# A change to a kernel

A Trainium2 kernel in raw Bass. Each change is traced through the code before it is run; then its result is given, and at the end why.

## The inputs

The reference program's inputs, by name, type and shape:

~~~text
x: float32 [8, 256, 512]
ctx_2048: float32 [8, 256, 512]
L0_xattn_Wi: float32 [1536, 16]
L0_xattn_bi: float32 [16]
L0_xattn_Wf: float32 [1536, 16]
L0_xattn_bf: float32 [16]
L0_xattn_ln_scale: float32 [512]
L0_ffn_w_gate: float32 [2048, 512]
L0_ffn_w_up: float32 [2048, 512]
L0_ffn_w_down: float32 [512, 2048]
~~~

## The kernel

This version passes the check below. Parts that the changes do not touch are left out, as marked.

~~~python
import concourse.bass as bass
from concourse import mybir
from contextlib import ExitStack
F32 = mybir.dt.float32
BF16 = mybir.dt.bfloat16
I32 = mybir.dt.int32
FP8 = mybir.dt.float8e4
ALU = mybir.AluOpType
ACT = mybir.ActivationFunctionType
AX = mybir.AxisListType
P = 128
B, S, E = 8, 256, 512
NH, DH = 16, 32
HC = E // P
HPC = P // DH
NCH = S // P
INNER = 2048
IC = INNER // P
TILES = B * NCH
MXB = 32
VW = DH + 1
SPLIT = 3
DROW = 32
DCN = 6
GK = 2 * NH
UN = 1024
UB = UN // MXB
XB = NCH * E // MXB
LN_EPS = 1e-5
EPS = 1e-6
NEG = -1e30
D_MAX = 1e18
EXPO = 0x7F800000
W_UNIT = 2.0 ** -4
INV_W = float(252 << 23)
W_SLOPE = 2.0 ** 22 * 0.8125
W_BASE = 2.0 ** 23 * 0.5625 * W_UNIT
W_LOW = -6.0 * W_UNIT
W_HIGH = (2.0 ** 23 * 2.1875 + 6.0) * W_UNIT
INV_A = float((254 - 4) << 23)
ACT_MAX = 7.5 * 2.0 ** -6
W_OUT = 1.0 / (4.0 * W_UNIT)
A_OUT = 16.0
PW = 1024
PC = PW // E
PK = PW // P
PB = PW // MXB
DVE_PRE, DVE_LINKS, FFN_LINKS, POOL_PRE, POOL_LINKS = 4, 17, 6, 2, 6
class Stage:
    def __init__(self, sem, per):
        self.sem, self.per = sem, per
    def at(self, step, k):
        return step * self.per + k + 1
    def two_back(self, step, k):
        first = isinstance(step, int) and step == 0
        return self.at(step, max(k - 1, 0) if first else k - 1)
    def unit(self, w):
        return self.at(w, 1)
    def unit_before(self, w, n):
        return self.at(0, 0) if isinstance(w, int) and w < n else self.at(w, 1 - n)
class Chain:
    def __init__(self, eng, sem, per):
        self.eng, self.sem, self.per = eng, sem, per
        self.base = self.k = self.before = 0
    def link(self, ins):
        self.tag(ins)
        self.wait()
    def tag(self, ins):
        self.k += 1
        ins.then_inc(self.sem, 1)
    def wait(self):
        self.eng.wait_ge(self.sem, self.base + self.k)
    def enter(self, rounds):
        if self.k:
            self.before, self.k = self.k, 0
        self.base = rounds * self.per + self.before
    def again(self):
        assert self.k == self.per, self.k
        self.k = 0
    def leave(self, rounds):
        self.base, self.k = self.before + rounds * self.per, 0
def kernel_body(nc, x, ctx_in, wi, bi, wf, bf, ln_scale, w_gate, w_up, w_down,
# ... lines 83 to 92 left out
    with ExitStack() as st:
        def sb(name, shape, dt=F32):
            return st.enter_context(nc.sbuf_tensor(name, shape, dt))
        def sem(name):
            return st.enter_context(nc.semaphore(name))
        def stage(name, per=1):
            stages.append(Stage(sem(name), per))
            return stages[-1]
        x1_dram = nc.dram_tensor("x1_scratch", [TILES, P, E], F32, kind="Internal").ap()
        gs_dram = nc.dram_tensor("gate_split_scratch", [2 * SPLIT, P, S], BF16, kind="Internal").ap()
        g5_dram = nc.dram_tensor("gate_carry_scratch", [P, P], F32, kind="Internal").ap()
# ... lines 104 to 118 left out
        def early_part(i):
            return early[:, i * NCH * E:(i + 1) * NCH * E].rearrange("p (c e) -> p c e", c=NCH)
# ... lines 121 to 141 left out
        DC = [sb(f"DC{n}", [P, HC * P]) for n in range(DCN)]
# ... lines 143 to 168 left out
        wm = sb("wm", [P, UN])
        wq = [sb(f"wq{u}", [P, UN], BF16) for u in range(2)]
        wam = [sb(f"wam{u}", [P, UB]) for u in range(2)]
        ws4 = [sb(f"ws4{u}", [P, UB]) for u in range(2)]
        winv = [sb(f"winv{u}", [P, UB]) for u in range(2)]
        pam = sb("pam", [P, PB])
        ps4 = [sb(f"ps4{u}", [P, PB]) for u in range(2)]
        pinv = sb("pinv", [P, PB])
        def spent(i):
            return kTa[:, i, :, :].rearrange("p a b -> p (a b)")
# ... lines 179 to 189 left out
        psA = st.enter_context(nc.psum_tensor("psA", [P, HPC, 512], F32))
        psB = [st.enter_context(nc.psum_tensor(f"psB{i}", [P, 512], F32)) for i in range(2)]
        psC = [st.enter_context(nc.psum_tensor(f"psC{i}", [P, 512], F32)) for i in range(2)]
# ... lines 193 to 228 left out
        y_ready = stage("y_ready")
        pow_ready = stage("pow_ready")
        m_ready = stage("m_ready")
        wn_ready = stage("wn_ready")
        wq_ready = stage("wq_ready")
        wT_mm = stage("wT_mm")
        wT_ev = stage("wT_ev")
# ... lines 236 to 280 left out
        block = st.enter_context(nc.Block())
        def blocks(ap):
            return ap.rearrange("p (a b) -> p a b", b=MXB)
        def spread(ap, n, width=MXB):
            return ap.unsqueeze(2).broadcast_to([P, n, width])
        def settle(eng):
            eng.sem_inc(waits_carried, 1)
        def pipeline(chain, eng, step):
            step(0, 0, 0, True, False)
            with eng.Fori(0, B // 2 - 1) as i:
                for q in range(2):
                    if chain and q == 0:
                        chain.enter(i)
                    step(2 * i + q + 1, 1 - q, i + q, False, False)
                if chain:
                    chain.again()
            if chain:
                chain.leave(B // 2 - 1)
            step(B - 1, 1, B // 2 - 1, False, True)
# ... lines 300 to 313 left out
        def after(p, n):
            return 1 - p, n + p
        @block.sync
        def _(sp):
# ... lines 318 to 322 left out
            def load_x(b, p):
                sp.dma_start(xt[p], x_v[b]).then_inc(x_ld[p], 16)
            def load_c(b, p):
                sp.dma_start(ct[p], ctx_v[b]).then_inc(c_ld[p], 16)
            def load_w(src, p, parts):
                dst = wraw[p][:, :].rearrange("p (t h) -> p t h", t=parts)
                sp.dma_start(dst, src).then_inc(w_ld[p], 16)
# ... lines 330 to 340 left out
            def pre_turn(b, p, n):
                sp.wait_ge(tr_done.sem, tr_done.at(b, 1))
                settle(sp)
                load_x(b + 2, p)
                sp.wait_ge(tr_done.sem, tr_done.at(b, 2))
                settle(sp)
                load_c(b + 2, p)
                sp.wait_ge(y_ready.sem, y_ready.unit(b))
                settle(sp)
                load_w(wd_v[b + 2], p, HC)
            with sp.Fori(0, B // 2 - 1) as i:
                for q in range(2):
                    pre_turn(2 * i + q, q, i)
            def load_gate(b):
                load_w(wg_v[b], 0, 2)
            def load_up(b):
                load_w(wu_v[b], 1, 2)
            def load_ctc(b):
                sp.dma_start(ctc[:, :], ctx_v[b][:, 0, :]).then_inc(ctc_ld, 16)
            def load_xr(b):
                sp.dma_start(xr, x_v[b]).then_inc(xr_ld, 16)
# ... lines 362 to 372 left out
            def load_carry(b):
                for j in range(HPC):
                    src = g5_dram[bass.ts(HPC * b + j, HC), :].rearrange("i t -> (i t)").unsqueeze(0)
                    sp.dma_start(g5b[DH * j:DH * (j + 1), :, :].rearrange("p i t -> p (i t)"),
                                 src.broadcast_to([DH, HC * P])).then_inc(g5b_ld, 16)
            sp.wait_ge(y_ready.sem, y_ready.unit(B - 2))
            load_gate(0)
            sp.wait_ge(y_ready.sem, y_ready.unit(B - 1))
            load_up(0)
            load_ctc(0)
            sp.wait_ge(y_ready.sem, y_ready.unit(B))
            load_gate(1)
            sp.wait_ge(split_ready, 1)
# ... lines 386 to 389 left out
            sp.wait_ge(tables_ready, 2)
            sp.wait_ge(gs_st, 16)
            sp.wait_ge(g5_st, 16)
            load_decay(0, 0)
            load_carry(0)
            sp.wait_ge(y_ready.sem, y_ready.unit(B + 1))
            load_up(1)
            sp.wait_ge(tr_done.sem, tr_done.at(B - 1, 2))
            load_xr(0)
            def store_x1(b):
                sp.wait_ge(x1_ready.sem, x1_ready.at(b, 1))
                settle(sp)
                sp.dma_start(x1_dram[bass.ts(b, NCH)].rearrange("c p e -> p c e"), x1).then_inc(x1_st, 16)
            def turn(b, p, first, weights):
                sp.wait_ge(d_mm.sem, d_mm.at(b, 1))
                settle(sp)
                load_decay(b + 1, 1 - p)
                sp.wait_ge(qs_ready.sem, qs_ready.at(b, 1))
                settle(sp)
                load_carry(b + 1)
                sp.wait_ge(state_mm.sem, state_mm.at(b, 1))
                settle(sp)
                load_ctc(b + 1)
                if weights:
                    sp.wait_ge(y_ready.sem, y_ready.unit(2 * b + B + 2))
                    settle(sp)
                    load_gate(b + 2)
                if not first:
                    store_x1(b - 1)
                    load_xr(b)
                if weights:
                    sp.wait_ge(y_ready.sem, y_ready.unit(2 * b + B + 3))
                    settle(sp)
                    load_up(b + 2)
            turn(0, 0, True, True)
            with sp.Fori(0, B // 2 - 2) as i:
                for q in range(2):
                    turn(2 * i + q + 1, 1 - q, False, True)
            turn(B - 3, 1, False, True)
            turn(B - 2, 0, False, False)
            store_x1(B - 2)
            load_xr(B - 1)
            store_x1(B - 1)
            sp.wait_ge(x1_st, 16 * B + 16)
            sp.wait_ge(inter_done.sem, inter_done.at(B - 1, 1))
            def load_x1(t, p):
                sp.dma_start(x1r[p], x1_dram[t]).then_inc(x1_ld[p], 16)
            load_x1(0, 0)
            load_x1(1, 1)
            with sp.Fori(0, TILES // 2 - 1) as i:
                for p in range(2):
                    sp.wait_ge(y_out.sem, y_out.at(2 * i + p, 1))
                    settle(sp)
                    sp.dma_start(out_v[2 * i + p], yo[p]).then_inc(out_st[p], 16)
                    load_x1(2 * i + p + 2, p)
            for p in range(2):
                sp.wait_ge(y_out.sem, y_out.at(TILES - 2 + p, 1))
                sp.dma_start(out_v[TILES - 2 + p], yo[p]).then_inc(out_st[p], 16)
            for p in range(2):
                sp.wait_ge(out_st[p], 16 * TILES // 2 + 16)
        @block.gpsimd
        def _(gp):
            nc.gpsimd.memset(ident[:, :], 0.0).then_inc(pool_init, 1)
            nc.gpsimd.memset(mhalf[:, :], -0.5)
            gp.wait_ge(pool_init, 1)
            nc.gpsimd.affine_select(out=ident[:, :], in_=ident[:, :], compare_op=ALU.not_equal, fill=1.0,
                                    base=0, pattern=[[-1, P]], channel_multiplier=1).then_inc(pool_init, 1)
            gp.wait_ge(pool_init, 2)
            nc.gpsimd.tensor_copy(identb[:, :], ident[:, :]).then_inc(pool_init, 1)
            ch = Chain(gp, pool_pre_step, 2 * POOL_PRE)
            def rsqrt(chain, dst, src, tmp, mean, negmean, bias):
                settle(gp)
                nc.gpsimd.tensor_scalar(negmean, mean, -1.0, 0.0, ALU.mult, ALU.add)
                chain.link(nc.gpsimd.tensor_scalar(tmp, src, 1.0, LN_EPS, ALU.mult, ALU.add))
                chain.link(nc.gpsimd.tensor_tensor(dst, tmp, mhalf[:, 0:NCH], ALU.pow))
                return nc.gpsimd.tensor_tensor(bias, negmean, dst, ALU.mult)
            def x_rsqrt(b):
                gp.wait_ge(mv_ready.sem, mv_ready.at(b, 1))
                gp.wait_ge(qn_ready.sem, qn_ready.at(b, 0))
                rsqrt(ch, rs1[:, :], mv[:, :, 1], rt1[:, :], mv[:, :, 0], nm1[:, :],
                      nb1[:, :]).then_inc(rs_ready.sem, 1)
            def tables():
                gp.wait_ge(dve_init, 1)
                nc.gpsimd.affine_select(out=mask[:, :], in_=mask[:, :], compare_op=ALU.is_ge, fill=NEG,
                                        base=0, pattern=[[1, P]],
                                        channel_multiplier=-1).then_inc(tables_ready, 1)
                done = 0
                for slot in range(2 * NCH):
                    for s in range(SPLIT):
                        if done:
                            gp.wait_ge(hot_step, done)
                        nc.gpsimd.affine_select(out=hot[:, :], in_=hot[:, :], compare_op=ALU.not_equal, fill=1.0,
                                                base=-(DROW * slot + SPLIT + HC * s), pattern=[[-1, HC]],
                                                channel_multiplier=1).then_inc(hot_step, 1)
                        done += 1
                nc.gpsimd.tensor_tensor(cen[:, :], cen[:, :], ident[:, :], ALU.add).then_inc(pool_init, 1)
            def gate_weights():
                gp.wait_ge(const_ld, 16 * 5)
                nc.gpsimd.tensor_tensor(wgt[:, HC:2 * HC, :], wgt[:, HC:2 * HC, :], wgt[:, 2 * HC:3 * HC, :],
                                        ALU.add).then_inc(wgt_ready, 1)
            def pre_step(b, p, n, first, last):
                if not last:
                    x_rsqrt(b + 1)
            x_rsqrt(0)
            tables()
            gate_weights()
            pipeline(ch, gp, pre_step)
            ch = Chain(gp, pool_step, 2 * POOL_LINKS)
            def head_rsqrt(b):
                var, guess, half, root = (sm[:, k] for k in (3, 4, 2, 0))
                gp.wait_ge(he_ready.sem, he_ready.at(b, 1))
                ch.link(nc.gpsimd.tensor_tensor(half, guess, guess, ALU.mult))
                ch.link(nc.gpsimd.tensor_tensor(half, half, var, ALU.mult))
                settle(gp)
                ch.link(nc.gpsimd.tensor_scalar(half, half, -0.5, 1.5, ALU.mult, ALU.add))
                nc.gpsimd.tensor_tensor(root, guess, half, ALU.mult).then_inc(hr_ready.sem, 1)
            def residual(b):
                hn = sq.rearrange("p c h d -> p c (h d)")
                gp.wait_ge(hn_ready.sem, hn_ready.at(b, 1))
                ch.link(nc.gpsimd.tensor_tensor(hn, hn, lns[:, :].unsqueeze(1).broadcast_to([P, NCH, E]), ALU.mult))
                gp.wait_ge(xr_ld, 16 * b + 16)
                gp.wait_ge(x1_st, 16 * b + 16)
                gp.wait_ge(xn_ready.sem, xn_ready.at(b, 0))
                settle(gp)
                nc.gpsimd.tensor_tensor(x1, hn, xr, ALU.add).then_inc(x1_ready.sem, 1)
            def x1_rsqrt(b):
                gp.wait_ge(mv2_ready.sem, mv2_ready.at(b, 1))
                gp.wait_ge(xn_ready.sem, xn_ready.at(b, 0))
                rsqrt(ch, rs2[:, :], mv2[:, :, 1], rt2[:, :], mv2[:, :, 0], nm2[:, :],
                      nb2[:, :]).then_inc(rs2_ready.sem, 1)
            def weigh(b, p):
                gp.wait_ge(gT_ev, 1)
                gp.wait_ge(vp_ready.sem, vp_ready.at(b, 1))
                gp.wait_ge(state_mm.sem, state_mm.at(b, 0))
                settle(gp)
                nc.gpsimd.tensor_tensor(vw[:, :, :].rearrange("p (i j) d -> p i j d", j=HPC),
                                        vp[p][:, 0, :, :].rearrange("p (i j) d -> p i j d", j=HPC),
                                        gT[:, NCH, bass.ts(b, NH)].rearrange("p (j i) -> p i j", i=HC).unsqueeze(3)
                                        .broadcast_to([P, HC, HPC, VW]), ALU.mult).then_inc(vw_ready.sem, 1)
            def carry_q(b, p):
                gp.wait_ge(g5b_ld, 16 * HPC * b + 16 * HPC)
                if not (isinstance(b, int) and b < 2):
                    gp.wait_ge(inter_done.sem, inter_done.at(b, -1))
                settle(gp)
                nc.gpsimd.tensor_tensor(qs[p][:, :, :], qTa[:, b, :, P:S], g5b[:, :, :], ALU.mult).then_inc(qs_ready.sem, 1)
            def back_x(b):
                gp.wait_ge(xc_ready.sem, xc_ready.at(b, 1))
                settle(gp)
                nc.gpsimd.tensor_tensor(blocks(xd[:, :]), blocks(xc[:, :]), spread(xs4[:, :], XB),
                                        ALU.mult).then_inc(xq_ready.sem, 1)
            def step(b, p, n, first, last):
                if not first:
                    head_rsqrt(b - 1)
                if not first:
                    residual(b - 1)
                if not last:
                    carry_q(b + 1, 1 - p)
                if not first:
                    x1_rsqrt(b - 1)
                if not last:
                    weigh(b + 1, 1 - p)
                if not first:
                    back_x(b - 1)
            weigh(0, 0)
            carry_q(0, 0)
            pipeline(ch, gp, step)
            def back_p(t, h):
                gp.wait_ge(q_ready.sem, q_ready.at(t, h + 1))
                gp.wait_ge(pT_mm.sem, pT_mm.two_back(t, h))
                settle(gp)
                nc.gpsimd.tensor_tensor(blocks(pd[h]), blocks(pc[h]),
                                        spread(ps4[h][:, :], PB), ALU.mult).then_inc(pq_ready.sem, 1)
            def add_x1(t, p, n):
                gp.wait_ge(x1_ld[p], 16 * n + 16)
                gp.wait_ge(out_st[p], 16 * n + 16)
                gp.wait_ge(y_ev.sem, y_ev.at(t, 1))
                settle(gp)
                nc.gpsimd.tensor_tensor(yo[p], x1r[p], ya[p], ALU.add).then_inc(y_out.sem, 1)
            head_rsqrt(B - 1)
            residual(B - 1)
            x1_rsqrt(B - 1)
            for h in range(2):
                back_p(0, h)
            back_x(B - 1)
            for h in range(2):
                back_p(1, h)
            add_x1(0, 0, 0)
            with gp.Fori(0, TILES // 2 - 1) as i:
                for p in range(2):
                    for h in range(2):
                        back_p(2 * i + 2 + p, h)
                    add_x1(2 * i + 1 + p, 1 - p, i + p)
            add_x1(TILES - 1, 1, TILES // 2 - 1)
        @block.scalar
        def _(act):
            act.preload_act_table_set("natural_log_exp_and_others")
            def x_norm(b, p):
                act.wait_ge(rs_ready.sem, rs_ready.at(b, 1))
                for c in range(NCH):
                    last = nc.scalar.activation(xt[p][:, c, :], xt[p][:, c, :], ACT.Identity, scale=rs1[:, c:c + 1],
                                                bias=nb1[:, c:c + 1])
                last.then_inc(qn_ready.sem, 1)
            def copy_T(b, k):
                act.wait_ge(tr_done.sem, tr_done.at(b, k + 1))
                for c in range(NCH):
                    last = nc.scalar.activation((qTa, kTa)[k][:, b, :, c * P:(c + 1) * P],
                                                psA[:, 2 * k + c, :].rearrange("p (i t) -> p i t", i=HC), ACT.Copy)
                last.then_inc(tr_ev.sem, 1)
            def round_const(w, p):
                act.wait_ge(pow_ready.sem, pow_ready.unit(w))
                nc.scalar.activation(wm[:, :], wm[:, :], ACT.Identity, scale=W_SLOPE,
                                     bias=wbase[:, 0:1]).then_inc(m_ready.sem, 1)
            def evac_gate_up(w, which, b):
                act.wait_ge(wT_mm.sem, wT_mm.unit(w))
                nc.scalar.activation((WgT, WuT)[which][:, :, bass.ts(b, 2 * P)],
                                     psC[1][:, :].bitcast(BF16).rearrange("p (c t) -> p c t", c=HC),
                                     ACT.Copy).then_inc(wT_ev.sem, 1)
            def evac_down(w, b):
                act.wait_ge(wT_mm.sem, wT_mm.unit(w))
                nc.scalar.activation(WdT[:, bass.ts(b, 2), :].rearrange("p a b -> p (a b)"), psC[1][:, :].bitcast(BF16),
                                     ACT.Copy).then_inc(wT_ev.sem, 1)
            def pre_step(b, p, n, first, last):
                if not last:
                    x_norm(b + 1, 1 - p)
                copy_T(b, 0)
                copy_T(b, 1)
                round_const(b, p)
                if not first:
                    evac_down(b - 1, b - 1)
            act.wait_ge(dve_init, 1)
            x_norm(0, 0)
            pipeline(None, act, pre_step)
            gch = Chain(act, act_gate_step, 0)
            act.wait_ge(gate_mm, 1)
            for k in range(2):
                for c in range(NCH):
                    src = psC[0][:, :].rearrange("p (b c k i j) -> p k c b j i", b=B, c=NCH, k=2, i=HC)[:, k, c]
                    last = nc.scalar.activation(gn[:, k, c, :].rearrange("p (b j i) -> p b j i", b=B, i=HC), src, ACT.Copy)
            last.then_inc(gn_ready, 1)
            evac_down(B - 1, B - 1)
            act.wait_ge(gtr_mm, 1)
# ... lines 631 to 637 left out
            def copy_v(b, p, c):
                act.wait_ge(v_mm.sem, v_mm.at(b, c + 1))
                if c == 0:
                    act.wait_ge(h_done.sem, h_done.at(b - 1, 0) if not isinstance(b, int) or b else h_done.at(0, 0))
                nc.scalar.activation(vp[p][:, c, :, 0:DH], psC[0][:, :].rearrange("p (h d) -> p h d", d=DH),
                                     ACT.Copy).then_inc(vp_ready.sem, 1)
# ... lines 644 to 655 left out
            def head_power(b):
                act.wait_ge(hv_ready.sem, hv_ready.at(b, 1))
                ch.link(nc.scalar.activation(sm[:, 4], sm[:, 3], ACT.Ln))
                nc.scalar.activation(sm[:, 4], sm[:, 4], ACT.Exp, scale=-0.5).then_inc(he_ready.sem, 1)
            def copy_state(b, p):
                if not (isinstance(b, int) and b < 2):
                    act.wait_ge(inter_done.sem, inter_done.at(b, -1))
                act.wait_ge(state_mm.sem, state_mm.at(b, 1))
                nc.scalar.activation(Sst[p][:, :, :].rearrange("p i d -> p (i d)"), psC[0][:, 0:HC * VW],
                                     ACT.Copy, scale=float(DH) ** -0.5).then_inc(state_ev.sem, 1)
            def exps(b, n):
                act.wait_ge(d_mm.sem, d_mm.at(b, n + 1))
                nc.scalar.activation(DC[n % DCN][:, :], psB[n % 2][:, :], ACT.Exp).then_inc(d_exp.sem, 1)
            def copy_h(b, p, c):
                if c == 0 and not (isinstance(b, int) and b < 2):
                    act.wait_ge(hn_ready.sem, hn_ready.at(b, -1))
                if c == 0:
                    act.wait_ge(h_done.sem, h_done.at(b, HPC))
                else:
                    act.wait_ge(inter_done.sem, inter_done.at(b, 1))
                nc.scalar.activation(hf[p][:, c, :, :].rearrange("p (i j) d -> p j i d", j=HPC),
                                     psA[:, :, 0:HC * VW].rearrange("p j (i d) -> p j i d", d=VW),
                                     ACT.Copy).then_inc(h_ev.sem, 1)
            def square(b, p):
                act.wait_ge(h_ev.sem, h_ev.at(b, 2))
                act.wait_ge(x1_ready.sem, x1_ready.at(b, 0))
                nc.scalar.activation(sq, hf[p][:, :, :, 0:DH], ACT.Square).then_inc(sq_ready.sem, 1)
            def x1_norm(b):
                act.wait_ge(rs2_ready.sem, rs2_ready.at(b, 1))
                act.wait_ge(xc_ready.sem, xc_ready.at(b, 0))
                for c in range(NCH):
                    last = nc.scalar.activation(xn[:, c, :], x1[:, c, :], ACT.Identity, scale=rs2[:, c:c + 1],
                                                bias=nb2[:, c:c + 1])
                last.then_inc(xn_ready.sem, 1)
            def evac_xq(b):
                act.wait_ge(xqT_mm.sem, xqT_mm.at(b, 1))
                nc.scalar.activation(spent_b[:, b, 0:NCH * E], psC[1][:, :].bitcast(BF16), ACT.Copy).then_inc(xqT_ev.sem, 1)
# ... lines 693 to 707 left out
                if not first:
                    x1_norm(b - 1)
                copy_h(b, p, 1)
                evac_gate_up(2 * b + B + 1, 1, b)
                if not last:
                    exps(b + 1, 0)
                    exps(b + 1, 1)
                    copy_v(b + 1, 1 - p, 0)
                    exps(b + 1, 2)
                    exps(b + 1, 3)
                square(b, p)
                if not last:
                    round_const(2 * b + B + 3, 1)
            round_const(B + 1, 1)
            for k in range(HPC):
                exps(0, k)
            pipeline2(ch, act, step)
            head_power(B - 1)
            def silu(t, h):
                act.wait_ge(p_ready.sem, p_ready.at(t, h))
                act.wait_ge(gate_done.sem, gate_done.at(t, h + 1))
                nc.scalar.activation(sg, psA[:, 0:PC, :].rearrange("p a b -> p (a b)"), ACT.Silu,
                                     scale=W_OUT * A_OUT).then_inc(silu_done.sem, 1)
            def pT_copy(t, h):
                act.wait_ge(down_done.sem, down_done.two_back(t, h))
                act.wait_ge(pT_mm.sem, pT_mm.at(t, h + 1))
                nc.scalar.activation(pTs[h], psB[h][:, :].bitcast(BF16), ACT.Copy).then_inc(pT_ev.sem, 1)
            def y_copy(t, p):
                act.wait_ge(down_done.sem, down_done.at(t, 2))
                act.wait_ge(y_out.sem, y_out.at(t, 0))
                nc.scalar.activation(ya[p], psC[p][:, :], ACT.Copy,
                                     scale=(W_OUT * A_OUT) ** 2).then_inc(y_ev.sem, 1)
            def tile(t, p):
                for h in range(2):
                    pT_copy(t - 1, h)
                    silu(t, h)
                y_copy(t - 1, p)
            act.preload_act_table_set("silu_and_others")
            silu(0, 0)
            evac_xq(B - 2)
            silu(0, 1)
            x1_norm(B - 1)
            tile(1, 0)
            evac_xq(B - 1)
            with act.Fori(0, TILES // 2 - 1) as i:
                for p in range(2):
                    tile(2 * i + 2 + p, 1 - p)
            for h in range(2):
                pT_copy(TILES - 1, h)
            y_copy(TILES - 1, 1)
        @block.vector
        def _(ve):
            nc.vector.memset(mask[:, :], 0.0)
            nc.vector.memset(hot[:, :], 0.0)
            nc.vector.memset(ones, 1.0)
            nc.vector.memset(wbase[:, :], W_BASE)
            nc.vector.memset(cen[:, :], 0.0).then_inc(dve_gate_step, 1)
            nc.vector.memset(statt[:, :, :], 0.0).then_inc(dve_gate_step, 1)
            ve.wait_ge(dve_gate_step, 2)
            for j in range(HPC):
                nc.vector.memset(cen[DH * j:DH * (j + 1), DH * j:DH * (j + 1)], -1.0 / DH)
            for slot in range(2 * NCH):
                nc.vector.memset(statt[DROW * slot:DROW * slot + SPLIT, :, :], 1.0)
            for p in range(2):
                last = nc.vector.memset(vp[p][:, :, :, DH:VW], 1.0)
            last.then_inc(dve_init, 1)
            ch = Chain(ve, dve_pre_step, 2 * DVE_PRE)
            def reduce_blocks(src, am):
                return nc.vector.tensor_reduce(am, src, AX.X, ALU.max, apply_absolute_value=True)
            def power(am, s4):
                return nc.vector.tensor_scalar(s4.bitcast(I32), am.bitcast(I32), EXPO, None, ALU.bitwise_and)
            def inverse(s4, inv, magic):
                return nc.vector.tensor_scalar(inv.bitcast(I32), s4.bitcast(I32), -1.0, magic, ALU.mult, ALU.add)
            def w_front(w, p, n):
                ve.wait_ge(w_ld[p], 16 * n + 16)
                ch.link(reduce_blocks(blocks(wraw[p][:, :]), wam[p][:, :]))
                ch.link(power(wam[p][:, :], ws4[p][:, :]))
                ch.link(inverse(ws4[p][:, :], winv[p][:, :], INV_W))
                nc.vector.tensor_tensor(blocks(wy[p][:, :]), blocks(wraw[p][:, :]), spread(winv[p][:, :], UB),
                                        ALU.mult).then_inc(y_ready.sem, 1)
            def w_pow(w, p):
                ve.wait_ge(y_ready.sem, y_ready.unit(w))
                nc.vector.tensor_scalar(wm[:, :].bitcast(I32), wy[p][:, :].bitcast(I32), EXPO, None,
                                        ALU.bitwise_and).then_inc(pow_ready.sem, 1)
            def w_round(w, p):
                ve.wait_ge(m_ready.sem, m_ready.unit(w))
                ch.link(nc.vector.scalar_tensor_tensor(out=wy[p][:, :], in0=wy[p][:, :], scalar=W_LOW, in1=wm[:, :],
                                                       op0=ALU.max, op1=ALU.add))
                ve.wait_ge(wT_mm.sem, wT_mm.unit_before(w, 2))
                nc.vector.scalar_tensor_tensor(out=wq[p][:, :], in0=wy[p][:, :], scalar=W_HIGH, in1=wm[:, :],
                                               op0=ALU.min, op1=ALU.subtract).then_inc(wn_ready.sem, 1)
            def w_back(w, p):
                ve.wait_ge(wn_ready.sem, wn_ready.unit(w))
                nc.vector.tensor_tensor(blocks(wq[p][:, :]), blocks(wq[p][:, :]), spread(ws4[p][:, :], UB),
                                        ALU.mult).then_inc(wq_ready.sem, 1)
            def x_stats(b, p, n):
                ve.wait_ge(x_ld[p], 16 * n + 16)
                ve.wait_ge(mv_ready.sem, mv_ready.at(b, 0))
                for c in range(NCH):
                    last = nc.vector.bn_stats(stt[:, c, :], xt[p][:, c, :])
                last.then_inc(st_ready.sem, 1)
                ve.wait_ge(st_ready.sem, st_ready.at(b, 1))
                ve.wait_ge(rs_ready.sem, rs_ready.at(b, 0))
                settle(ve)
                for c in range(NCH):
                    last = nc.vector.bn_aggr(mv[:, c, :], stt[:, c, :])
                last.then_inc(mv_ready.sem, 1)
            def pre_step(b, p, n, first, last):
                if not last:
                    x_stats(b + 1, *after(p, n))
                w_front(b, p, n)
                if not first:
                    w_round(b - 1, 1 - p)
                    w_back(b - 1, 1 - p)
                w_pow(b, p)
            x_stats(0, 0, 0)
            pipeline(ch, ve, pre_step)
            ch = Chain(ve, dve_gate_step, 0)
            ch.k = 2
            w_front(B, 0, B // 2)
            w_round(B - 1, 1)
            w_back(B - 1, 1)
            w_pow(B, 0)
            w_front(B + 1, 1, B // 2)
            ve.wait_ge(hot_step, 2 * NCH * SPLIT)
            nc.vector.tensor_copy(movt[:, :, :].rearrange("p j (i t) -> p j i t", t=P),
                                  hot[:, :].unsqueeze(1).unsqueeze(3).broadcast_to([P, HPC, HC, P])).then_inc(tables_ready, 1)
            ve.wait_ge(ls_ready, 1)
            ch.link(nc.vector.scalar_tensor_tensor(out=f2[:, :], in0=mn[:, :], scalar=-1.0, in1=ab[:, :],
                                                   op0=ALU.mult, op1=ALU.subtract))
            ch.link(nc.vector.tensor_tensor_scan(fc, ones, f2, 0.0, ALU.mult, ALU.add))
            ch.link(nc.vector.tensor_tensor(ga, ig, fc, ALU.subtract))
            ch.link(nc.vector.tensor_tensor_scan(gmx, ga, ga, -3e38, ALU.max, ALU.max))
            nc.vector.tensor_scalar(spl[:, 0, :], gmx, -1.0, None, ALU.mult)
            ch.link(nc.vector.tensor_scalar(ng, gmx, -1.0, None, ALU.mult))
            nc.vector.tensor_tensor(nms, ng, fc, ALU.subtract).then_inc(decay_ready, 1)
            ch.tag(nc.vector.tensor_copy(spl[:, SPLIT, :], ga))
            ch.link(nc.vector.tensor_tensor(f2, ng, spl[:, 0, :], ALU.subtract))
            ch.tag(nc.vector.tensor_tensor(fc, ga, spl[:, SPLIT, :], ALU.subtract))
            ch.link(nc.vector.tensor_copy(spl[:, 1, :], f2))
            ch.tag(nc.vector.tensor_copy(spl[:, SPLIT + 1, :], fc))
            nc.vector.tensor_tensor(spl[:, 2, :], f2, spl[:, 1, :], ALU.subtract)
            ch.wait()
            nc.vector.tensor_tensor(spl[:, SPLIT + 2, :], fc, spl[:, SPLIT + 1, :],
                                    ALU.subtract).then_inc(split_ready, 1)
            w_round(B, 0)
            w_back(B, 0)
            w_pow(B + 1, 1)
            ch = Chain(ve, dve_step, 2 * DVE_LINKS)
            def c_mult(b, n):
                ve.wait_ge(qk_done.sem, qk_done.at(b, n + 1))
                ve.wait_ge(d_exp.sem, d_exp.at(b, n + 1))
                nc.vector.scalar_tensor_tensor(out=DC[n % DCN][:, :], in0=psA[:, n % HPC, :], scalar=float(DH) ** -0.5,
                                               in1=DC[n % DCN][:, :], op0=ALU.mult, op1=ALU.mult).then_inc(c_ready.sem, 1)
            def head_var(b, p):
                n = hf[p][:, :, :, DH]
                ve.wait_ge(h_ev.sem, h_ev.at(b, 2))
                ch.tag(nc.vector.scalar_tensor_tensor(out=sm[:, 0], in0=n, scalar=-1.0, in1=n, op0=ALU.mult, op1=ALU.max))
                ve.wait_ge(sq_ready.sem, sq_ready.at(b, 1))
                ch.wait()
                low = gT[:, 0:NCH, bass.ts(b, NH)].rearrange("p c (j i) -> p c i j", i=HC)
                ch.link(nc.vector.tensor_tensor(sm[:, 1].rearrange("p c (i j) -> p c i j", j=HPC),
                                                sm[:, 0].rearrange("p c (i j) -> p c i j", j=HPC), low, ALU.max))
                ch.link(nc.vector.tensor_scalar(sm[:, 1], sm[:, 1], EPS, D_MAX, ALU.add, ALU.min))
                nc.vector.scalar_tensor_tensor(out=sm[:, 0], in0=sm[:, 1], scalar=EPS, in1=sm[:, 1],
                                               op0=ALU.mult, op1=ALU.mult)
                ch.link(nc.vector.reduce_sum(sm[:, 2], sq, AX.X))
                nc.vector.scalar_tensor_tensor(out=sm[:, 3], in0=sm[:, 2], scalar=1.0 / DH, in1=sm[:, 0],
                                               op0=ALU.mult, op1=ALU.add).then_inc(hv_ready.sem, 1)
            def head_norm(b, p):
                ve.wait_ge(hr_ready.sem, hr_ready.at(b, 1))
                nc.vector.tensor_tensor(sq.rearrange("p c h d -> p (c h) d"),
                                        hf[p][:, :, :, 0:DH].rearrange("p c h d -> p (c h) d"),
                                        spread(sm[:, 0].rearrange("p c h -> p (c h)"), NCH * NH),
                                        ALU.mult).then_inc(hn_ready.sem, 1)
            def x1_stats(b):
                ve.wait_ge(x1_ready.sem, x1_ready.at(b, 1))
                for c in range(NCH):
                    last = nc.vector.bn_stats(st2[:, c, :], x1[:, c, :])
                ch.link(last)
                settle(ve)
                for c in range(NCH):
                    last = nc.vector.bn_aggr(mv2[:, c, :], st2[:, c, :])
                last.then_inc(mv2_ready.sem, 1)
            def x1_round(b):
                flat = xn.rearrange("p c e -> p (c e)")
                ve.wait_ge(xn_ready.sem, xn_ready.at(b, 1))
                ch.link(reduce_blocks(blocks(flat), xam[:, :]))
                ve.wait_ge(xq_ready.sem, xq_ready.at(b, 0))
                ch.link(power(xam[:, :], xs4[:, :]))
                ch.link(inverse(xs4[:, :], xinv[:, :], INV_A))
                settle(ve)
                ch.link(nc.vector.tensor_tensor(blocks(x8[:, :]), blocks(flat), spread(xinv[:, :], XB), ALU.mult,
                                                saturate=False))
                ve.wait_ge(xqT_mm.sem, xqT_mm.at(b, 0))
                settle(ve)
                nc.vector.tensor_scalar(xc[:, :], x8[:, :], ACT_MAX, -ACT_MAX, ALU.min,
                                        ALU.max).then_inc(xc_ready.sem, 1)
            def step(b, p, n, first, last):
                for k in range(HPC):
                    c_mult(b, k)
                if not first:
                    head_var(b - 1, 1 - p)
                if not last:
                    w_front(2 * b + B + 2, 0, b + B // 2 + 1)
                w_round(2 * b + B + 1, 1)
                if not first:
                    head_norm(b - 1, 1 - p)
                w_back(2 * b + B + 1, 1)
                for k in range(HPC, 2 * HPC):
                    c_mult(b, k)
                if not last:
                    w_pow(2 * b + B + 2, 0)
                if not first:
                    x1_stats(b - 1)
                if not last:
                    w_front(2 * b + B + 3, 1, b + B // 2 + 1)
                    w_round(2 * b + B + 2, 0)
                    w_back(2 * b + B + 2, 0)
                if not first:
                    x1_round(b - 1)
                if not last:
                    w_pow(2 * b + B + 3, 1)
            pipeline(ch, ve, step)
            head_var(B - 1, 1)
            head_norm(B - 1, 1)
            fch = Chain(ve, dve_ffn_step, 2 * FFN_LINKS)
            def pair(t, h):
                ve.wait_ge(silu_done.sem, silu_done.at(t, h + 1))
                ve.wait_ge(up_done.sem, up_done.at(t, h + 1))
                nc.vector.tensor_tensor(pr, sg, psA[:, PC:2 * PC, :].rearrange("p a b -> p (a b)"),
                                        ALU.mult).then_inc(p_ready.sem, 1)
                ve.wait_ge(p_ready.sem, p_ready.at(t, h + 1))
                fch.link(reduce_blocks(blocks(pr), pam[:, :]))
                ve.wait_ge(pq_ready.sem, pq_ready.two_back(t, h))
                fch.link(power(pam[:, :], ps4[h][:, :]))
                inverse(ps4[h][:, :], pinv[:, :], INV_A).then_inc(s4_ready.sem, 1)
                ve.wait_ge(s4_ready.sem, s4_ready.at(t, h + 1))
                settle(ve)
                fch.link(nc.vector.tensor_tensor(blocks(p8), blocks(pr), spread(pinv[:, :], PB), ALU.mult,
                                                 saturate=False))
                settle(ve)
                nc.vector.tensor_scalar(pc[h], p8, ACT_MAX, -ACT_MAX, ALU.min,
                                        ALU.max).then_inc(q_ready.sem, 1)
            pair(0, 0)
            x1_stats(B - 1)
            pair(0, 1)
            x1_round(B - 1)
            pair(1, 0)
            pair(1, 1)
            with ve.Fori(0, TILES // 2 - 1) as i:
                fch.enter(i)
                for p in range(2):
                    for h in range(2):
                        pair(2 * i + 2 + p, h)
                fch.again()
            fch.leave(TILES // 2 - 1)
        @block.tensor
        def _(pe):
            pe.wait_ge(pool_init, 3)
            gate_out = psC[0][:, :].rearrange("p (b c k) -> p b c k", b=B, c=NCH)
            def transpose_q(b, p, first):
                pe.wait_ge(qn_ready.sem, qn_ready.at(b, 1))
                if not first:
                    pe.wait_ge(tr_ev.sem, tr_ev.at(b, -1))
                for c in range(NCH):
                    for i4 in range(HC):
                        last = nc.tensor.transpose(psA[:, c, i4 * P:(i4 + 1) * P], xt[p][:, c, i4 * P:(i4 + 1) * P],
                                                   ident[:, :])
                last.then_inc(tr_done.sem, 1)
            def transpose_k(b, p, n, first):
                pe.wait_ge(c_ld[p], 16 * n + 16)
                if not first:
                    pe.wait_ge(tr_ev.sem, tr_ev.at(b, 0))
                for c in range(NCH):
                    for i4 in range(HC):
                        last = nc.tensor.transpose(psA[:, NCH + c, i4 * P:(i4 + 1) * P],
                                                   ct[p][:, c, i4 * P:(i4 + 1) * P], ident[:, :])
                last.then_inc(tr_done.sem, 1)
            def gate_bias():
                pe.wait_ge(dve_init, 1)
                pe.wait_ge(const_ld, 16 * 5)
                pe.wait_ge(wgt_ready, 1)
                nc.tensor.matmul(psC[0][:, :].rearrange("p (a k) -> p a k", k=GK), ones[0:1, 0:P],
                                 brow[0:1, :].unsqueeze(1).broadcast_to([1, B * NCH, GK]), start=True, stop=False,
                                 skip_group_check=True)
            def gates(b):
                pe.wait_ge(tr_ev.sem, tr_ev.at(b, 2))
                settle(pe)
                for c in range(NCH):
                    for k in range(2 * HC):
                        src = (qTa if k < HC else kTa)[:, b, k % HC, c * P:(c + 1) * P]
                        last = nc.tensor.matmul(gate_out[:, b, c, :], src, wgt[:, k, :], start=False,
                                                stop=k == 2 * HC - 1, skip_group_check=True)
                return last
            def w_transpose(w, p, order):
                pe.wait_ge(wT_ev.sem, wT_ev.unit_before(w, 1))
                pe.wait_ge(wq_ready.sem, wq_ready.unit(w))
                dst = psC[1][:, :].bitcast(BF16)
                for s, d in order:
                    last = nc.tensor.transpose(dst[:, d * P:(d + 1) * P], wq[p][:, s * P:(s + 1) * P], identb[:, :])
                last.then_inc(wT_mm.sem, 1)
            rows_order = [(t * HC + c, c * 2 + t) for c in range(HC) for t in range(2)]
            cols_order = [(t * 2 + k, k * HC + t) for k in range(2) for t in range(HC)]
            def pre_step(b, p, n, first, last):
                transpose_q(b, p, first)
                transpose_k(b, p, n, first)
                if first:
                    gate_bias()
                else:
                    gates(b - 1)
                    w_transpose(b - 1, 1 - p, cols_order)
# ... lines 1020 to 1028 left out
            def centre(b, c):
                if c == 0:
                    pe.wait_ge(state_ev.sem, state_ev.at(b, 0))
                else:
                    pe.wait_ge(vp_ready.sem, vp_ready.at(b, 1))
                settle(pe)
                for i4 in range(HC):
                    last = nc.tensor.matmul(psC[0][:, i4 * P:(i4 + 1) * P], kTa[:, b, i4, c * P:(c + 1) * P], cen[:, :],
                                            start=True, stop=True)
                last.then_inc(v_mm.sem, 1)
            def state(b):
                pe.wait_ge(ctc_ld, 16 * b + 16)
                pe.wait_ge(vp_ready.sem, vp_ready.at(b, 2))
                pe.wait_ge(vw_ready.sem, vw_ready.at(b, 1))
                for h in range(NH):
                    i4, j = divmod(h, HPC)
                    last = nc.tensor.matmul(psC[0][DH * j:DH * (j + 1), i4 * VW:(i4 + 1) * VW],
                                            ctc[:, DH * h:DH * (h + 1)], vw[:, h, :], start=True, stop=True)
                last.then_inc(state_mm.sem, 1)
            def qk(b, c):
                pe.wait_ge(h_ev.sem, h_ev.at(b, c))
                settle(pe)
                for i4 in range(HC):
                    for j in range(HPC):
                        r = slice(DH * j, DH * (j + 1))
                        last = nc.tensor.matmul(psA[:, j, i4 * P:(i4 + 1) * P], kTa[r, b, i4, c * P:(c + 1) * P],
                                                qTa[r, b, i4, c * P:(c + 1) * P], start=True, stop=True)
                        if i4 == HC - 1:
                            last.then_inc(qk_done.sem, 1)
# ... lines 1058 to 1068 left out
            def heads(b, p, n):
                c, j = divmod(n, HPC)
                if j == 0:
                    pe.wait_ge(vp_ready.sem, vp_ready.at(b, c + 1))
                pe.wait_ge(c_ready.sem, c_ready.at(b, n + 1))
                for i4 in range(HC):
                    last = nc.tensor.matmul(psA[:, j, i4 * VW:(i4 + 1) * VW], DC[n % DCN][:, i4 * P:(i4 + 1) * P],
                                            vp[p][:, c, HPC * i4 + j, :], start=i4 == 0, stop=c == 0, skip_group_check=True)
                last.then_inc(h_done.sem, 1)
            def inter(b, p):
                pe.wait_ge(state_ev.sem, state_ev.at(b, 1))
                pe.wait_ge(qs_ready.sem, qs_ready.at(b, 1))
                for i4 in range(HC):
                    for j in range(HPC):
                        r = slice(DH * j, DH * (j + 1))
                        last = nc.tensor.matmul(psA[:, j, i4 * VW:(i4 + 1) * VW], qs[p][r, i4, :], Sst[p][r, i4, :],
                                                start=False, stop=True, skip_group_check=True)
                last.then_inc(inter_done.sem, 1)
            def x_transpose(b):
                pe.wait_ge(xq_ready.sem, xq_ready.at(b, 1))
                dst = psC[1][:, :].bitcast(BF16)
                for k in range(NCH * HC):
                    last = nc.tensor.transpose(dst[:, k * P:(k + 1) * P], xd[:, k * P:(k + 1) * P], identb[:, :])
                last.then_inc(xqT_mm.sem, 1)
            def decay_qk(b, p):
                decay(b, p, 0)
                qk(b, 0)
                decay(b, p, 1)
            def step(b, p, n, first, last):
# ... lines 1098 to 1104 left out
                if b >= 2:
                    pe.wait_ge(wT_ev.sem, wT_ev.unit(2 * b + B))
                    x_transpose(b - 2)
                state(b)
# ... lines 1109 to 1136 left out
            def gate(t, b, q, h):
                pe.wait_ge(silu_done.sem, silu_done.at(t, h))
                for a in range(PC):
                    for c in range(HC):
                        last = nc.tensor.matmul(psA[:, a, :], xqT[q][:, b, c * P:(c + 1) * P],
                                                WgT[:, c, h * PW + a * E:h * PW + (a + 1) * E],
                                                start=c == 0, stop=c == HC - 1)
                last.then_inc(gate_done.sem, 1)
            def up(t, b, q, h):
                pe.wait_ge(p_ready.sem, p_ready.at(t, h))
                for a in range(PC):
                    for c in range(HC):
                        last = nc.tensor.matmul(psA[:, PC + a, :], xqT[q][:, b, c * P:(c + 1) * P],
                                                WuT[:, c, h * PW + a * E:h * PW + (a + 1) * E],
                                                start=c == 0, stop=c == HC - 1)
                last.then_inc(up_done.sem, 1)
            def p_transpose(t, h):
                pe.wait_ge(pT_ev.sem, pT_ev.two_back(t, h))
                pe.wait_ge(pq_ready.sem, pq_ready.at(t, h + 1))
                dst = psB[h][:, :].bitcast(BF16)
                for k in range(PK):
                    last = nc.tensor.transpose(dst[:, k * P:(k + 1) * P], pd[h][:, k * P:(k + 1) * P], identb[:, :])
                last.then_inc(pT_mm.sem, 1)
            def down(t, p, h):
                if h == 0:
                    pe.wait_ge(y_ev.sem, y_ev.at(t, 0))
                pe.wait_ge(pT_ev.sem, pT_ev.at(t, h + 1))
                for k in range(PK):
                    last = nc.tensor.matmul(psC[p][:, :], pTs[h][:, k * P:(k + 1) * P], WdT[:, PK * h + k, :],
                                            start=h == 0 and k == 0, stop=h == 1 and k == PK - 1)
                last.then_inc(down_done.sem, 1)
            def tile(t, b, q):
                for h in range(2):
                    p_transpose(t - 1, h)
                    gate(t, b, q, h)
                    up(t, b, q, h)
                    down(t - 1, 1 - q, h)
            pe.wait_ge(h_ev.sem, h_ev.at(B - 1, 2))
            pe.wait_ge(wT_ev.sem, wT_ev.unit(3 * B - 1))
            for h in range(2):
                gate(0, 0, 0, h)
# ... lines 1178 to 1190 left out
_INS = ['x', 'ctx_2048', 'L0_xattn_Wi', 'L0_xattn_bi', 'L0_xattn_Wf', 'L0_xattn_bf', 'L0_xattn_ln_scale',
        'L0_ffn_w_gate', 'L0_ffn_w_up', 'L0_ffn_w_down']
_OUTS = [((8, 256, 512), 'float32')]
def kernel(**inputs):
# ... lines 1195 to 1200 left out
    for name in _INS:
        a = _np.ascontiguousarray(inputs[name])
        arrays[f"in_{name}_dram"] = a
        args.append(nc.dram_tensor(f"in_{name}_dram", a.shape, _mybir.dt.from_np(a.dtype), kind="ExternalInput").ap())
    for i, (shape, dtype) in enumerate(_OUTS):
        dt = _mybir.dt.from_np(_np.dtype(dtype))
        args.append(nc.dram_tensor(f"out_{i}_dram", shape, dt, kind="ExternalOutput").ap())
# ... lines 1208 to 1211 left out
~~~

## The check

Each version is built for the chip and then run in the instruction-level simulator with its race detector on. The run must end, and the outputs must be finite and agree with the reference within bounds. A version can fail by a data race, a semaphore race, a deadlock, NaN or inf, wrong values, a read of memory that it has not written, or a refusal by the build. The simulator fills memory that was never written with NaN and refuses most reads of bytes that still belong to an earlier tile. The race detector takes semaphore waits and drains, with what follows from them, as order. Queue order serves between TensorE's matmuls and transposes, except in the row-tile case below; on another engine it does not order a compute instruction's write after an earlier compute instruction's read, whatever the distance. It also counts as data races, when nothing orders them, two engines on one PSUM bank and 32-partition quadrant, reads included; two matmuls from different row tiles of one tiling mode into one bank and quadrant; and two Pool instructions in which different Q7 cores both read or both write the same 16 partitions, the cores being counted from each operand's start partition. A wait on an engine's compute instruction covers its earlier compute instructions. Most reads of SBUF or PSUM bytes last written under another tensor's name are refused, padding included.

## Change 1, to the kernel above

~~~diff
--- before.py
+++ after.py
@@ -463,6 +463,11 @@
                 chain.link(nc.gpsimd.tensor_scalar(tmp, src, 1.0, LN_EPS, ALU.mult, ALU.add))
                 chain.link(nc.gpsimd.tensor_tensor(dst, tmp, mhalf[:, 0:NCH], ALU.pow))
                 return nc.gpsimd.tensor_tensor(bias, negmean, dst, ALU.mult)
+            def w_back(w, p):
+                gp.wait_ge(wn_ready.sem, wn_ready.unit(w))
+                settle(gp)
+                nc.gpsimd.tensor_tensor(blocks(wq[p][:, :]), blocks(wq[p][:, :]), spread(ws4[p][:, :], UB),
+                                        ALU.mult).then_inc(wq_ready.sem, 1)
             def x_rsqrt(b):
                 gp.wait_ge(mv_ready.sem, mv_ready.at(b, 1))
                 gp.wait_ge(qn_ready.sem, qn_ready.at(b, 0))
@@ -490,6 +495,8 @@
             def pre_step(b, p, n, first, last):
                 if not last:
                     x_rsqrt(b + 1)
+                if not first:
+                    w_back(b - 1, 1 - p)
             x_rsqrt(0)
             tables()
             gate_weights()
@@ -544,13 +551,17 @@
                     residual(b - 1)
                 if not last:
                     carry_q(b + 1, 1 - p)
+                w_back(2 * b + B + 1, 1)
                 if not first:
                     x1_rsqrt(b - 1)
                 if not last:
+                    w_back(2 * b + B + 2, 0)
                     weigh(b + 1, 1 - p)
                 if not first:
                     back_x(b - 1)
+            w_back(B - 1, 1)
             weigh(0, 0)
+            w_back(B, 0)
             carry_q(0, 0)
             pipeline(ch, gp, step)
             def back_p(t, h):
@@ -781,12 +792,14 @@
             def w_front(w, p, n):
                 ve.wait_ge(w_ld[p], 16 * n + 16)
                 ch.link(reduce_blocks(blocks(wraw[p][:, :]), wam[p][:, :]))
+                ve.wait_ge(wq_ready.sem, wq_ready.unit_before(w, 2))
                 ch.link(power(wam[p][:, :], ws4[p][:, :]))
                 ch.link(inverse(ws4[p][:, :], winv[p][:, :], INV_W))
                 nc.vector.tensor_tensor(blocks(wy[p][:, :]), blocks(wraw[p][:, :]), spread(winv[p][:, :], UB),
                                         ALU.mult).then_inc(y_ready.sem, 1)
             def w_pow(w, p):
                 ve.wait_ge(y_ready.sem, y_ready.unit(w))
+                ve.wait_ge(wn_ready.sem, wn_ready.unit_before(w, 1))
                 nc.vector.tensor_scalar(wm[:, :].bitcast(I32), wy[p][:, :].bitcast(I32), EXPO, None,
                                         ALU.bitwise_and).then_inc(pow_ready.sem, 1)
             def w_round(w, p):
@@ -796,10 +809,6 @@
                 ve.wait_ge(wT_mm.sem, wT_mm.unit_before(w, 2))
                 nc.vector.scalar_tensor_tensor(out=wq[p][:, :], in0=wy[p][:, :], scalar=W_HIGH, in1=wm[:, :],
                                                op0=ALU.min, op1=ALU.subtract).then_inc(wn_ready.sem, 1)
-            def w_back(w, p):
-                ve.wait_ge(wn_ready.sem, wn_ready.unit(w))
-                nc.vector.tensor_tensor(blocks(wq[p][:, :]), blocks(wq[p][:, :]), spread(ws4[p][:, :], UB),
-                                        ALU.mult).then_inc(wq_ready.sem, 1)
             def x_stats(b, p, n):
                 ve.wait_ge(x_ld[p], 16 * n + 16)
                 ve.wait_ge(mv_ready.sem, mv_ready.at(b, 0))
@@ -818,7 +827,6 @@
                 w_front(b, p, n)
                 if not first:
                     w_round(b - 1, 1 - p)
-                    w_back(b - 1, 1 - p)
                 w_pow(b, p)
             x_stats(0, 0, 0)
             pipeline(ch, ve, pre_step)
@@ -826,7 +834,6 @@
             ch.k = 2
             w_front(B, 0, B // 2)
             w_round(B - 1, 1)
-            w_back(B - 1, 1)
             w_pow(B, 0)
             w_front(B + 1, 1, B // 2)
             ve.wait_ge(hot_step, 2 * NCH * SPLIT)
@@ -851,7 +858,6 @@
             nc.vector.tensor_tensor(spl[:, SPLIT + 2, :], fc, spl[:, SPLIT + 1, :],
                                     ALU.subtract).then_inc(split_ready, 1)
             w_round(B, 0)
-            w_back(B, 0)
             w_pow(B + 1, 1)
             ch = Chain(ve, dve_step, 2 * DVE_LINKS)
             def c_mult(b, n):
@@ -913,7 +919,6 @@
                 w_round(2 * b + B + 1, 1)
                 if not first:
                     head_norm(b - 1, 1 - p)
-                w_back(2 * b + B + 1, 1)
                 for k in range(HPC, 2 * HPC):
                     c_mult(b, k)
                 if not last:
@@ -923,7 +928,6 @@
                 if not last:
                     w_front(2 * b + B + 3, 1, b + B // 2 + 1)
                     w_round(2 * b + B + 2, 0)
-                    w_back(2 * b + B + 2, 0)
                 if not first:
                     x1_round(b - 1)
                 if not last:
~~~

### Trace

1. The hunks in order.
 - Pool gains `w_back(w, p)`: wait on `wn_ready`, `settle(gp)`, a multiply in place on `wq[p]` by `ws4[p]`, increment of `wq_ready`.
 - Pool `pre_step` calls `w_back(b - 1, 1 - p)`.
 - Pool `step` calls `w_back` for 2b+9 and, unless last, 2b+10; the prologue calls it for 7 and 8 around `weigh(0, 0)`.
 - Vector `w_front` gains a `wq_ready` wait before `power`; `w_pow` gains a `wn_ready` wait before writing `wm`.
 - Vector loses its `w_back` and its five calls, with their `wn_ready` waits.

2. Is the index set complete? Pool pre steps b=1..7 give w=0..6. The prologue gives 7 and 8. Step 0 gives 9 and 10, step 3 gives 15 and 16, step 6 gives 21 and 22, step 7 gives 23. That is 0..23 in order, one each. Slots: 7 uses 1, 8 uses 0, 2b+9 uses 1, 2b+10 uses 0. They match `w_front`.

3. Semaphore values: `unit(w)` is w+2, and `unit_before(w, n)` is w+2-n, or 1 for small integer w. `w_front(0)` waits for 1, the level already implied by `unit(0)`=2 after one unit. In the first loop trip, symbolic w=1 gives `wq_ready` >= 1. At w=2 the value is 2, unit 0. At w=23 it is 23, unit 21. Only Pool posts the unit increments, in program order.

4. Does Pool read finished data? `w_round` increments `wn_ready` on its last write to `wq[p]`, and the Pool wait asks for exactly that unit. `power` wrote `ws4[p]` earlier on Vector and was itself waited for by `ch.link`. Both reads are ordered.

5. Can Vector overwrite what Pool still reads? `power` for w overwrites `ws4[p]`, read by Pool for w-2. The inserted `wq_ready.unit_before(w, 2)` stands before it. For `wq[p]`, `w_round` waits for `wT_mm` of w-2, and that transpose waited for `wq_ready` of w-2. Ordered through PE.

6. Which hazards hung on the removed waits? `wm`: `w_round(w-1)` reads it twice, then `w_pow(w)` writes it; the new `wn_ready.unit_before(w, 1)` covers both reads. At w=1 the value is 2, posted by `w_round(0)` just above. `wy[p]`: `w_front(w)` writes it after `w_round(w-2)` read it; the `wq_ready` wait implies Pool saw `wn_ready` for w-2. `wam` and `winv` are covered by chain links and the `y_ready` wait in `w_pow`. `w_round` rewriting `wy` after `w_pow` read it follows `pow_ready`, then `m_ready`. `st2`, `x8` and `xam` still have the links of `w_front` and `x1_round` between uses. No `ch.link` was removed, so `again` sees the same counts.

7. Legality: the multiply has SBUF operands starting at partition 0, with the ordinary block broadcast used by `back_x`. The Trainium skill's GPSIMD page lets a core run ahead of its neighbours between Pool instructions; here every Q7 core stays on its own 16 partitions, and the producer is Vector behind a semaphore. No PSUM operand appears.

8. Deadlock in the pre phase? Vector step b needs Pool's unit b-2, issued in Pool step b-1 after `x_rsqrt(b)`. That needs `x_stats(b)` from Vector step b-1 and `x_norm(b - 1)`. `w_round(b-2)` also lies in Vector step b-1. Everything points backwards. `w_front(9)` needs unit 7, which Pool issues right after its pipeline.

9. Main loop, middle b=3: Pool passes `residual(2)` and `carry_q(4)`, then unit 15. `head_norm(2)` follows `w_round(15)` on Vector, and neither needs unit 15 back. `carry_q(4)` needs SP's turn 3, preceded by `y_ready` of 15 in Vector step 2, which needs unit 13, already issued in Pool step 2. `w_front(17)` needs unit 15, on Pool ahead of `x1_rsqrt(2)`. Unit 16 needs `w_round(16)`, which follows that `w_front`. `weigh(4)` comes afterwards and nothing above it needs it.

10. Prologue: does `weigh(0, 0)` block unit 8 for ever? It needs `gT_ev` and `vp_ready` of chunk 0. A cycle would need `gT_ev` or chunk 0's `copy_v` to wait, directly or through other engines, for weight unit 8. In the printed step, `copy_v(b + 1, 1 - p, 0)` belongs to step b, one step before units 2(b+1)+8 are due. The first placement is left out (step partly so), and no printed line shows the cycle.

11. Weighing: the riskiest access is Pool's read of `ws4[p]` against the later `power`, closed by `ve.wait_ge(wq_ready.sem, wq_ready.unit_before(w, 2))`. The `wm` reuse is closed by the new wait in `w_pow`. The remaining doubt is the prologue order in step 10. The forecast is a pass.

Verdict before the run: it passes the check (chance of passing: 83 in 100).

### Result

The version passed the check. It also gave the right result on a Trainium2 chip.

## Why change 1 passed

A near version failed with a data race:

~~~text
RaceCondition: Single-core race (core 0)
WRITE(wm) without proper synchronization with prior op READ(wm) which is DVE instruction #39, but this WRITE is only synchronized with DVE instructions through #38.
Prior Instruction I-1886 : DVE TensorScalarPtr wait:S[wT_mm]>=R[DVE_tmp_1841] out=[dt.bfloat16@wq0_set:[[1024, 128], [1, 1024]]] in=[dt.float32@wy0_set:[[1024, 128], [1, 1024]], 1146880.375, dt.float32@wm_set:[[1024, 128], [1, 1024]]] op0=AluOpType.min reverse0=False op1=AluOpType.subtract reverse1=False apply_transpose=False is_tensor_scalar_addr=False is_scalar_tensor_tensor=True is_tensor_tensor_scan=False negate_second_output=False  update:S[wn_ready]++1
[cut]
~~~

From that version to this one:

~~~diff
--- before.py
+++ after.py
@@ -800,4 +800,5 @@
             def w_pow(w, p):
                 ve.wait_ge(y_ready.sem, y_ready.unit(w))
+                ve.wait_ge(wn_ready.sem, wn_ready.unit_before(w, 1))
                 nc.vector.tensor_scalar(wm[:, :].bitcast(I32), wy[p][:, :].bitcast(I32), EXPO, None,
                                         ALU.bitwise_and).then_inc(pow_ready.sem, 1)
~~~

The easiest break was the reuse of `wm`. `w_round(w-1)` reads `wm` twice, the second time in the instruction that writes `wq[p]`. `w_pow(w)` then rewrites `wm` on the same engine. In the passing kernel, Vector's own `w_back` stood between them and its `ve.wait_ge(wn_ready.sem, wn_ready.unit(w))` covered that second read. With `w_back` on Pool, nothing left in `w_pow` does: its `y_ready` wait covers only `w_front`, which comes before `w_round`.

The near version lacks only `ve.wait_ge(wn_ready.sem, wn_ready.unit_before(w, 1))`. Its message names a WRITE of `wm` against the read in I-1886, the `min`/`subtract` instruction that writes `wq0` and updates `wn_ready`: the second instruction of `w_round`. The writer is not named; it is likely `w_pow`. Order reached #38, likely the linked first instruction of `w_round`, and missed #39. The added wait asks for the increment on that very read: for w=1 the value is 2, posted by `w_round(0)`.

The deciding rule is the check's: queue order on an engine other than TensorE does not order a compute instruction's write after an earlier compute instruction's read. What the near version would do on a chip is not run.

The other reuse, `ws4[p]` under Pool's read, is closed by `wq_ready.unit_before(w, 2)` before `power`.

The trace in hindsight. The forecast was right. Step 6 decided it: it asks which hazards hung on the removed waits, names `wm`, and closes it with the line whose absence gave the near version its race. Its value recounts: symbolic w=1 gives 1+2-1=2, which is `unit(0)`. The index set 0..23, the five removed calls and the step 9 units 13, 15, 16 and 17 also recount. Step 11 ranks `ws4[p]` as riskiest, with `wm` second; the one failing run shown concerns `wm`. Step 10 rested on left-out lines for the place of the first `copy_v`. The run ended, and the chip gave the right result, so that doubt about a prologue deadlock is settled.

To carry over. When an operation moves from one engine to another, list what its wait ordered for the instructions left behind, especially a later write into a scratch buffer that an earlier instruction of the same Vector queue still reads, and find the wait that now covers the last read.
